# A change to a kernel

A Trainium2 kernel in Tile. Each change is traced through the code before it is run; then its result is given, and at the end why.

## The inputs

The reference program's inputs, by name, type and shape:

~~~text
x: float32 [128, 128, 2048]
itok_B_0_15: int32 [128]
itok_B_8_3872: int32 [128]
L0_cond_weights: float32 [16, 128, 128]
L1_cond_log_dt: float32 [128]
L1_cond_C: float32 [128, 64, 2]
L1_cond_log_A_real: float32 [128, 64]
L1_cond_A_imag: float32 [128, 64]
L1_cond_D: float32 [128]
~~~

## The kernel

This version passes the check below.

~~~python
import math
from contextlib import ExitStack, nullcontext
import concourse.bass as bass
import concourse.tile as tile
from concourse import mybir
from concourse.masks import make_identity
F32 = mybir.dt.float32
FR = mybir.dt.float32r
I32 = mybir.dt.int32
U8 = mybir.dt.uint8
AF = mybir.ActivationFunctionType
ALU = mybir.AluOpType
PSUM = bass.MemoryType.PSUM
DRAM = bass.MemoryType.DRAM
P = 128
NB = 128
T = 2048
SEGS = (4, 4)
NSEG = len(SEGS)
HG = 8
NPIECE = 16
NREP = 32
FILL = (3, 3)
PRIO = 200
PACE = 4
GEN1 = 5
PINS = "av"
SWAP = [k ^ 1 for k in range(32)]
NST = 64
SEG0 = [2 * P * sum(SEGS[:k]) for k in range(NSEG)]
MAGIC = 12582912.0
LOG2E = 1.4426950408889634
LN2_HI = 0.693359375
LN2_LO = -2.12194440e-4
def _inv2pi():
    v = 1.0 / (2.0 * math.pi)
    c1 = math.floor(v * 2**14) / 2**14
    c2 = math.floor((v - c1) * 2**26) / 2**26
    return c1, c2, v - c1 - c2
C1, C2, C3 = _inv2pi()
def _body(ctx, tc, x, cond, lens, w0, log_dt, cmat, log_ar, a_im, dvec, out):
    nc = tc.nc
    H = P
    const = ctx.enter_context(tc.tile_pool(name="const", bufs=1))
    dram = ctx.enter_context(tc.tile_pool(name="dram", bufs=1, space=DRAM))
    ps_y = ctx.enter_context(tc.tile_pool(name="ps_y", bufs=1, space=PSUM))
    ps_u = ctx.enter_context(tc.tile_pool(name="ps_u", bufs=2, space=PSUM))
    ps_a = ctx.enter_context(tc.tile_pool(name="ps_a", bufs=4, space=PSUM))
    xin_pool = ctx.enter_context(tc.tile_pool(name="xin", bufs=3))
    wb_pool = ctx.enter_context(tc.tile_pool(name="wb", bufs=4))
    xt_d = [dram.tile([H, P, n, P], F32, name=f"xt{s}") for s, n in enumerate(2 * m for m in SEGS)]
    kp_d = dram.tile([H, 383], F32, name="kp_d")
    rep_d = [dram.tile([NREP, HG, 383], F32, name=f"rep{g}") for g in range(H // HG)]
    tab_d = dram.tile([H // HG, P, 6, HG * 16], F32, name="tab_d")
    car_d = [dram.tile([H, P, NB], F32, name=f"car{s}") for s in range(NSEG - 1)]
    ident = const.tile([P, P], F32, name="ident")
    make_identity(nc, ident)
    lr = const.tile([P, H], F32, name="lr")
    li = const.tile([P, H], F32, name="li")
    mask = [const.tile([P, 2, m, NB], U8, name=f"mask{s}") for s, m in enumerate(SEGS)]
    gidx = const.tile([1, NB], I32, name="gidx")
    wsb = const.tile([P, 16, P], F32, name="wsb")
    def bcast(src, n):
        return bass.AP(tensor=src.tensor, offset=src.offset, ap=[[0, P], [1, n]])
    pinned = [False]
    picks = []
    def pin(ins):
        return tc.keep_in_program_order(ins) if pinned[0] else ins
    def dma(*args):
        return pin(nc.sync.dma_start(*args))
    def mm(*args, **kw):
        return pin(nc.tensor.matmul(*args, **kw))
    def tr(*args):
        return pin(nc.tensor.transpose(*args))
    def acopy(*args):
        return pina(nc.scalar.copy(*args))
    def vec(op, *args):
        return pinv(getattr(nc.vector, op)(*args))
    def pina(ins):
        return tc.keep_in_program_order(ins) if pinned[0] and "a" in PINS else ins
    def pinv(ins):
        return tc.keep_in_program_order(ins) if pinned[0] and "v" in PINS else ins
    class First:
        def __init__(self, s, pools):
            self.s, self.pools = s, pools
            self.nch = 2 * SEGS[s]
            self.bs = P // self.nch
            self.ng = NB // self.bs
            self.banks = self.nch // 4
            self.xb = 8 // self.nch
            self.n = NB * self.banks
            self.at = 0
            self.fetched = 0
            self.xi, self.wb = {}, {}
            self.stage = None
        def fetch(self):
            s, b0 = self.s, self.fetched * self.xb
            if b0 >= NB:
                return
            assert self.fetched <= (self.at // self.banks) // self.xb + 2
            self.fetched += 1
            ts = self.nch * P
            xi = xin_pool.tile([P, self.xb, ts], F32, tag="xi", name=f"xi{s}_{b0}")
            dma(xi, x[b0 : b0 + self.xb, :, SEG0[s] : SEG0[s] + ts].rearrange("b c t -> c b t"))
            for k in range(self.xb):
                b = b0 + k
                wb = wb_pool.tile([P, P], F32, tag="wb", name=f"wb{s}_{b}")
                with tc.issue_after(picks[-4].ins) if len(picks) >= 4 else nullcontext():
                    at = nc.gpsimd.value_load(gidx[0:1, b : b + 1], min_val=0, max_val=15 * P)
                    picks.append(
                        pin(nc.gpsimd.tensor_copy(wb, wsb.rearrange("p k d -> p (k d)")[:, bass.ds(at, P)]))
                    )
                self.xi[b], self.wb[b] = xi[:, k], wb
        def unit(self, ahead=2):
            b, half = divmod(self.at, self.banks)
            g, bi = divmod(b, self.bs)
            if bi == 0 and half == 0:
                self.stage = self.pools[g % len(self.pools)].tile([P, H, self.nch, self.bs], F32, tag="stage", name=f"stage{self.s}_{g}")
            while self.fetched <= b // self.xb + ahead and self.fetched * self.xb < NB:
                self.fetch()
            ps = ps_a.tile([P, 4, P], F32, tag="aux", name=f"l0_{self.s}_{b}_{half}")
            for k in range(4):
                c = half * 4 + k
                mm(ps[:, k, :], self.xi[b][:, c * P : (c + 1) * P], self.wb[b], start=True, stop=True)
            acopy(self.stage[:, :, half * 4 : half * 4 + 4, bi].rearrange("p d c -> p c d"), ps)
            self.at += 1
            if bi == self.bs - 1 and half == self.banks - 1:
                stores.extend((self.s, g, self.stage, k) for k in range(NPIECE))
    stores = []
    def store():
        if stores:
            s, g, stage, k = stores.pop(0)
            q = H // NPIECE
            hs = slice(k * q, (k + 1) * q)
            dma(
                xt_d[s][hs, :, g, :].rearrange("h t n -> t h n"),
                stage[:, hs].rearrange("p h c b -> p h (c b)"),
            )
    def prep(pool, tabp):
        v = nc.vector
        def small(name, w=NST, dt=F32, tag=None):
            return pool.tile([P, w], dt, tag=tag or name, name=name)
        nc.sync.dma_start(wsb, w0.rearrange("k c d -> c k d"))
        v.tensor_tensor(wsb, wsb, ident[:, None, :].to_broadcast([P, 16, P]), ALU.add)
        nc.sync.dma_start(gidx, cond.rearrange("(o b) -> o b", o=1))
        v.tensor_scalar(gidx, gidx, P, None, ALU.mult)
        yield
        lni = small("ci2", NB, I32)
        nc.sync.dma_start(lni, bcast(lens, NB))
        lnf = small("lnf", NB)
        v.tensor_copy(lnf, lni)
        ti = small("ti", T // P, I32)
        nc.gpsimd.iota(ti, [[P, T // P]], base=0, channel_multiplier=1)
        tf = small("tf", T // P)
        v.tensor_copy(tf, ti)
        for s in range(NSEG):
            for c in range(2 * SEGS[s]):
                k = SEG0[s] // P + c
                v.tensor_scalar(mask[s][:, c % 2, c // 2, :], lnf, tf[:, k : k + 1], None, ALU.is_gt)
        yield
        ldt = small("ldt", 1)
        nc.sync.dma_start(ldt, log_dt.rearrange("(h o) -> h o", o=1))
        cc = small("cc", 2 * NST)
        nc.sync.dma_start(cc, cmat.rearrange("h n r -> h (n r)"))
        la = small("la")
        nc.sync.dma_start(la, log_ar)
        ai = small("ai")
        nc.sync.dma_start(ai, a_im)
        def exp_parts(xv, w, tag):
            n, r, u = (pool.tile([P, 16 * NST], F32, tag="b4", bufs=6, name=f"e{k}_{tag}")[:, :w] for k in range(3))
            v.tensor_scalar(r, xv, -87.0, 88.0, ALU.max, ALU.min)
            v.tensor_scalar(n, r, LOG2E, MAGIC, ALU.mult, ALU.add)
            v.tensor_scalar(n, n, -MAGIC, None, ALU.add)
            v.scalar_tensor_tensor(r, n, -LN2_HI, r, ALU.mult, ALU.add)
            v.scalar_tensor_tensor(r, n, -LN2_LO, r, ALU.mult, ALU.add)
            v.tensor_scalar(u, r, 1.0 / 5040, None, ALU.mult)
            for k in (720, 120, 24, 6, 2):
                v.scalar_tensor_tensor(u, u, 1.0 / k, r, ALU.add, ALU.mult)
            v.scalar_tensor_tensor(r, u, 1.0, r, ALU.add, ALU.mult)
            sc = pool.tile([P, 16 * NST], I32, tag="b4", bufs=6, name=f"i_{tag}")
            v.tensor_scalar(sc[:, :w], n, 127.0, 8388608.0, ALU.add, ALU.mult)
            return r, sc[:, :w].bitcast(F32)
        def rnd(dst, src, grid=1.0):
            v.tensor_scalar(dst, src, MAGIC * grid, None, ALU.add)
            v.tensor_scalar(dst, dst, -MAGIC * grid, None, ALU.add)
        dt = small("dt", 1)
        p_, s_ = exp_parts(ldt, 1, "dt")
        v.scalar_tensor_tensor(dt, p_, 1.0, s_, ALU.add, ALU.mult)
        ea = small("ea")
        p_, s_ = exp_parts(la, NST, "la")
        v.scalar_tensor_tensor(ea, p_, 1.0, s_, ALU.add, ALU.mult)
        re = small("re")
        v.tensor_scalar(re, ea, dt[:, 0:1], -1.0, ALU.mult, ALU.mult)
        th = small("th")
        v.tensor_scalar(th, ai, dt[:, 0:1], None, ALU.mult)
        yield
        th1r = small("th1", NST, FR)
        v.tensor_copy(th1r, th)
        th1 = th1r.bitcast(F32)
        th2 = small("th2")
        v.tensor_sub(th2, th, th1)
        a0 = small("a0")
        a1 = small("a1")
        a2 = small("a2")
        fhi = small("fhi")
        flo = small("flo")
        v.tensor_scalar(a0, th1, C1, None, ALU.mult)
        rnd(a1, a0)
        v.tensor_sub(a0, a0, a1)
        v.tensor_scalar(a1, th2, C1, None, ALU.mult)
        v.scalar_tensor_tensor(a1, th1, C2, a1, ALU.mult, ALU.add)
        v.tensor_scalar(a2, th2, C2, None, ALU.mult)
        v.scalar_tensor_tensor(a2, th, C3, a2, ALU.mult, ALU.add)
        v.tensor_add(fhi, a0, a1)
        rnd(fhi, fhi, 2.0**-12)
        v.tensor_sub(a0, a0, fhi)
        v.tensor_add(a0, a0, a1)
        v.tensor_add(flo, a0, a2)
        yield
        NP9 = 9 * NST
        ang = pool.tile([P, 2, NP9], F32, tag="ang", name="ang")
        g = ang[:, 0, :]
        q = ang[:, 1, :]
        for k in range(9):
            v.tensor_scalar(g[:, k * NST : (k + 1) * NST], fhi, float(2**k), None, ALU.mult)
        rnd(q, g)
        v.tensor_sub(g, g, q)
        for k in range(9):
            gk = g[:, k * NST : (k + 1) * NST]
            v.scalar_tensor_tensor(gk, flo, float(2**k), gk, ALU.mult, ALU.add)
        rnd(q, g)
        v.tensor_sub(g, g, q)
        v.tensor_scalar(q, g, 0.25, None, ALU.add)
        tmp = pool.tile([P, 16 * NST], F32, tag="b4", bufs=6, name="tmp9")[:, :NP9]
        rnd(tmp, q)
        v.tensor_sub(q, q, tmp)
        v.tensor_scalar(ang, ang, 2.0 * math.pi, None, ALU.mult)
        v.tensor_scalar(ang, ang, -3.1415925, 3.1415925, ALU.max, ALU.min)
        yield
        sh = small("sh")
        nc.scalar.activation(sh, g[:, :NST], AF.Sin, scale=0.5)
        nc.scalar.activation(ang, ang, AF.Sin)
        sn, cs = g, q
        rem = pool.tile([P, 16 * NST], F32, tag="b4", bufs=6, name="rem")[:, :NP9]
        for k in range(9):
            v.tensor_scalar(rem[:, k * NST : (k + 1) * NST], re, float(2**k), None, ALU.mult)
        p_, s_ = exp_parts(rem, NP9, "mag")
        er = small("er")
        v.tensor_scalar(a0, s_[:, :NST], -1.0, None, ALU.add)
        v.tensor_mul(a1, p_[:, :NST], s_[:, :NST])
        v.tensor_add(a0, a0, a1)
        v.tensor_mul(a0, a0, cs[:, :NST])
        v.tensor_mul(a1, sh, sh)
        v.scalar_tensor_tensor(er, a1, -2.0, a0, ALU.mult, ALU.add)
        v.scalar_tensor_tensor(rem, p_, 1.0, s_, ALU.add, ALU.mult)
        v.tensor_mul(sn, sn, rem)
        v.tensor_mul(cs, cs, rem)
        yield
        def pw(k):
            return cs[:, k * NST : (k + 1) * NST], sn[:, k * NST : (k + 1) * NST]
        ccv = cc.rearrange("p (n r) -> p n r", r=2)
        c0, c1 = ccv[:, :, 0], ccv[:, :, 1]
        ei = pw(0)[1]
        nr, ni, csr, csi, cpr = (
            small(n, tag=t) for n, t in (("nr", "th"), ("ni", "th2"), ("csr", "flo"), ("csi", "la"), ("cpr", "re"))
        )
        cpi = small("cpi")
        v.tensor_mul(nr, c0, er)
        v.tensor_mul(a0, c1, ei)
        v.tensor_sub(nr, nr, a0)
        v.tensor_mul(ni, c0, ei)
        v.tensor_mul(a0, c1, er)
        v.tensor_add(ni, ni, a0)
        den = small("den", tag="fhi")
        v.tensor_mul(den, ea, ea)
        v.tensor_mul(a0, ai, ai)
        v.tensor_add(den, den, a0)
        v.tensor_mul(csr, ni, ai)
        v.tensor_mul(a0, nr, ea)
        v.tensor_sub(csr, csr, a0)
        v.tensor_mul(csi, ni, ea)
        v.tensor_mul(a0, nr, ai)
        v.tensor_add(csi, csi, a0)
        v.tensor_scalar(csi, csi, -1.0, None, ALU.mult)
        v.reciprocal(a1, den)
        v.tensor_mul(csr, csr, a1)
        v.tensor_mul(csi, csi, a1)
        yield
        def cmul(o_r, o_i, x_r, x_i, y_r, y_i, t):
            v.tensor_mul(o_r, x_r, y_r)
            v.tensor_mul(t, x_i, y_i)
            v.tensor_sub(o_r, o_r, t)
            v.tensor_mul(o_i, x_r, y_i)
            v.tensor_mul(t, x_i, y_r)
            v.tensor_add(o_i, o_i, t)
        l1r, l1i = pw(0)
        cmul(cpr, cpi, csr, csi, l1r, l1i, a0)
        gr, gi, hr, hi, zr, zi = (pool.tile([P, 16, NST], F32, tag="b4", bufs=6, name=f"pw{k}") for k in range(6))
        def scratch():
            return pool.tile([P, 8, NST], F32, tag="t2", name="ctmp")
        def cmul16(o, x, y):
            y = [a[:, None, :].to_broadcast([P, 8, NST]) for a in y]
            ctmp = scratch()
            for k in range(2):
                c = slice(8 * k, 8 * k + 8)
                cmul(o[0][:, c], o[1][:, c], x[0][:, c], x[1][:, c], *y, ctmp)
        def powers(o_r, o_i, k0):
            ctmp = scratch()
            v.memset(o_r[:, 0, :], 1.0)
            v.memset(o_i[:, 0, :], 0.0)
            b_r, b_i = pw(k0)
            v.tensor_copy(o_r[:, 1, :], b_r)
            v.tensor_copy(o_i[:, 1, :], b_i)
            for lev in range(1, 4):
                n = 2**lev
                b_r, b_i = (a[:, None, :].to_broadcast([P, n, NST]) for a in pw(k0 + lev))
                cmul(o_r[:, n : 2 * n, :], o_i[:, n : 2 * n, :], o_r[:, :n, :], o_i[:, :n, :],
                     b_r, b_i, ctmp[:, :n, :])
        powers(gr, gi, 0)
        yield
        powers(hr, hi, 4)
        yield
        def emit_table(idx, rows, name):
            tab = tabp.tile([P, H, 16], F32, tag="tab", name=f"tab_{name}")
            for qd in range(4):
                asm = pool.tile([P, 4, NST, 2], F32, tag="t2", name=f"asm_{name}_{qd}")
                for r, (src, f) in enumerate(rows):
                    v.tensor_scalar(asm[:, :, :, r], src[:, qd * 4 : qd * 4 + 4, :], f, None, ALU.mult)
                pt = ps_y.tile([P, 4, H], F32, tag=f"y{qd % 2}", name=f"pt_{name}_{qd}")
                for k in range(4):
                    nc.tensor.transpose(pt[:, k, :], asm[:, k].rearrange("p n r -> p (n r)"), ident)
                nc.scalar.copy(tab[:, :, qd * 4 : qd * 4 + 4].rearrange("p h k -> p k h"), pt)
                yield tab
            if idx is not None:
                nc.sync.dma_start(
                    tab_d[:, :, idx, :].rearrange("g p n -> p g n"),
                    tab.rearrange("p (g h) k -> p g (h k)", h=HG),
                )
        def run_table(holder, *args):
            for tab in emit_table(*args):
                holder[0] = tab
                yield
        hold = [None]
        yield from run_table(hold, 4, ((hr, 2.0), (hi, -2.0)), "a1c")
        a1c = hold[0]
        cmul16((zr, zi), (gr, gi), (csr, csi))
        yield
        yield from run_table(hold, None, ((zr, 1.0), (zi, 1.0)), "cg")
        cg = hold[0]
        zt = pool.tile([P, 127], F32, tag="zt", name="zt")
        v.memset(zt, 0.0)
        nc.sync.dma_start(kp_d[:, 0:127], zt)
        d1 = pool.tile([1, H], F32, tag="d1", name="d1")
        nc.sync.dma_start(d1, dvec.rearrange("(o h) -> o h", o=1))
        v.tensor_scalar(d1, d1, 1.0, None, ALU.add)
        for q4 in range(4):
            kp = ps_u.tile([16, 32, 16], F32, tag="u", name=f"kp{q4}")
            hq = slice(q4 * 32, q4 * 32 + 32)
            for k in range(32):
                h = q4 * 32 + k
                nc.tensor.matmul(kp[:, k, :], a1c[:, h, :], cg[:, h, :], start=True, stop=True)
            ksb = pool.tile([16, 32, 16], F32, tag="t2", name=f"ksb{q4}")
            nc.scalar.copy(ksb, kp)
            v.tensor_add(ksb[0:1, :, 0], ksb[0:1, :, 0], d1[:, hq])
            nc.sync.dma_start(kp_d[hq, 127:383].rearrange("h (i j) -> i h j", j=16), ksb)
            yield
        cmul16((zr, zi), (hr, hi), (cpr, cpi))
        yield
        yield from run_table(hold, 0, ((gr, 1.0), (gr, 1.0)), "gr")
        yield from run_table(hold, 1, ((gi, 1.0), (gi, 1.0)), "gi")
        yield from run_table(hold, 2, ((zr, 1.0), (zi, 1.0)), "a1b")
        yield from run_table(hold, 3, ((zi, -1.0), (zr, 1.0)), "a2b")
        yield from run_table(hold, 5, ((hi, -2.0), (hr, -2.0)), "a2c")
        asm = pool.tile([P, 4, NST, 2], F32, tag="t2", name="asm_l")
        b_r, b_i = pw(8)
        for r in range(2):
            v.tensor_copy(asm[:, 0, :, r], b_r)
            v.tensor_scalar(asm[:, 1, :, r], b_i, 2.0 * r - 1.0, None, ALU.mult)
        pt = ps_y.tile([P, 4, H], F32, tag="y0", name="pt_l")
        for k in range(2):
            nc.tensor.transpose(pt[:, k, :], asm[:, k].rearrange("p n r -> p (n r)"), ident)
        nc.scalar.copy(lr, pt[:, 0, :])
        nc.scalar.copy(li, pt[:, 1, :])
        yield
    stage_pool = ctx.enter_context(tc.tile_pool(name="stage", bufs=1))
    with ExitStack() as st:
        stage_pool0 = st.enter_context(tc.tile_pool(name="stage0", bufs=1))
        prep_pool = st.enter_context(tc.tile_pool(name="prep", bufs=1))
        tab_pool = st.enter_context(tc.tile_pool(name="tabp", bufs=2))
        gen = prep(prep_pool, tab_pool)
        next(gen)
        first = First(0, (stage_pool0, stage_pool))
        done = False
        for k in range(first.n):
            first.unit()
            store()
            if k % PACE == 0 and not done and next(gen, 0) == 0:
                done = True
        for _ in gen:
            pass
        for _ in range(2):
            store()
    with ExitStack() as st:
        xs_pool = st.enter_context(tc.tile_pool(name="xs", bufs=3))
        s_pool = st.enter_context(tc.tile_pool(name="st", bufs=2))
        xr_pool = st.enter_context(tc.tile_pool(name="xr", bufs=3))
        o_pool = st.enter_context(tc.tile_pool(name="o", bufs=2))
        w_pool = st.enter_context(tc.tile_pool(name="wts", bufs=2))
        g_pool = st.enter_context(tc.tile_pool(name="gen", bufs=1))
        units = [(s, h) for s in range(NSEG) for h in range(H)]
        U = {}
        def w_load(s, h0):
            if s == 0 and h0 % HG == 0:
                dma(
                    rep_d[h0 // HG],
                    bass.AP(tensor=kp_d[0:1, 0:1].tensor, offset=kp_d[h0 : h0 + 1, 0:1].offset,
                            ap=[[0, NREP], [383, HG], [1, 383]]),
                )
            if h0 % HG == 0:
                tabs = w_pool.tile([P, 6, HG, 16], F32, tag="tabs", name=f"tabs{s}_{h0}")
                dma(tabs.rearrange("p a h k -> p a (h k)"), tab_d[h0 // HG])
                U["tabs"] = tabs
            traw = g_pool.tile([P, 2, 256], F32, tag="traw", bufs=2, name=f"traw{s}_{h0}")
            for q in range(0, P, NREP):
                r0 = rep_d[h0 // HG][0:1, h0 % HG : h0 % HG + 1, 127 - q : 128 - q]
                dma(
                    traw[q : q + NREP],
                    bass.AP(tensor=r0.tensor, offset=r0.offset, ap=[[HG * 383 - 1, NREP], [383, 2], [1, 256]]),
                )
            U[(s, h0, "l")] = (U["tabs"], traw)
        def w_gen(s, h0):
            tabs, traw = U[(s, h0, "l")]
            k0 = h0 % HG
            tmp = g_pool.tile([P, 2, 16, 16], F32, tag="gtmp", name=f"gtmp{s}_{h0}")
            d3 = [P, 16, 16]
            made = []
            for a1, a2, rev, name in ((2, 3, True, "bt"), (4, 5, False, "cr")):
                o = g_pool.tile([P, 2, 16, 16], F32, tag=name, name=f"{name}{s}_{h0}")
                made.append(o)
                if name == "cr":
                    U[(s, h0, "g")] = (traw, *made)
                for k in range(2):
                    x1, x2, g1, g2 = (tabs[:, i, k0 + k, :] for i in (a1, a2, 0, 1))
                    if rev:
                        x1, x2, g1, g2 = (a[:, ::-1] for a in (x1, x2, g1, g2))
                    i1, i2 = (a[:, :, None].to_broadcast(d3) for a in (x1, x2))
                    j1, j2 = (a[:, None, :].to_broadcast(d3) for a in (g1, g2))
                    yield pin(nc.gpsimd.tensor_tensor(o[:, k], i1, j1, ALU.mult))
                    yield pin(nc.gpsimd.tensor_tensor(tmp[:, k], i2, j2, ALU.mult))
                yield pin(nc.gpsimd.tensor_tensor(o, o, tmp, ALU.add))
        gens = []
        def gen_some(k):
            while gens and k > 0:
                if next(gens[0], None) is None:
                    gens.pop(0)
                else:
                    k -= 1
        def w_parts(s, h0, name, shape, src):
            hi = w_pool.tile(shape, FR, tag=name + "h", name=f"{name}h{s}_{h0}")
            acopy(hi, src)
            lo = w_pool.tile(shape, FR, tag=name + "l", name=f"{name}l{s}_{h0}")
            for k in range(2):
                w = U.setdefault((s, h0 + k, "w"), {})
                w[name + "h"], w[name + "l"] = hi[:, k], lo[:, k]
            return lambda: vec("tensor_sub", lo, src, hi.bitcast(F32))
        def w_split_b(s, h0):
            bt = U[(s, h0, "g")][1]
            pb = ps_a.tile([P, 2, 2, P], F32, tag="aux", name=f"pb{s}_{h0}")
            for k in range(2):
                for half in range(2):
                    tr(pb[:, k, half, :], bt[:, k, half * 8 : half * 8 + 8, :].rearrange("p i j -> p (i j)"), ident)
            los.append(w_parts(s, h0, "b", [P, 2, 2, P], pb))
        def w_split_tc(s, h0):
            traw, bt, cr = U.pop((s, h0, "g"))
            U.pop((s, h0, "l"))
            los.append(w_parts(s, h0, "t", [P, 2, 256], traw))
            los.append(w_parts(s, h0, "c", [P, 2, 256], cr.rearrange("p h i j -> p h (i j)")))
        los = []
        def w_split_lo():
            if los:
                return los.pop(0)()
        def load(u):
            s, h = u
            nch = 2 * SEGS[s]
            xr = xr_pool.tile([P, nch, P], F32, tag="xr", name=f"xr{s}_{h}")
            dma(xr, xt_d[s][h])
            U[(*u, "xr")] = xr
        def carry_load(u):
            s, h = u
            sr = s_pool.tile([P, SEGS[s], NB], F32, tag="sr", bufs=3, name=f"sr{s}_{h}")
            if s > 0:
                dma(sr[:, 0, :], car_d[s - 1][h])
            U[(*u, "sr")] = sr
        def split_x(u):
            s, h = u
            m = SEGS[s]
            bs = P // (2 * m)
            xr = U.pop((*u, "xr")).rearrange("p g (c r b) -> p g c r b", r=2, b=bs)
            xp = xs_pool.tile([P, 2, m, NB], F32, tag="xp", bufs=4, name=f"xp{s}_{h}")
            for r in range(2):
                acopy(
                    xp[:, r].rearrange("p c (g b) -> p c g b", b=bs),
                    xr[:, :, :, r, :].rearrange("p g c b -> p c g b"),
                )
            U[(*u, "x")] = xp
        def split_h(u):
            s, h = u
            xp = U[(*u, "x")]
            xh = xs_pool.tile([P, 2, SEGS[s] * NB], FR, tag="xh", name=f"xh{s}_{h}")
            for r in range(2):
                acopy(xh[:, r], xp[:, r].rearrange("p c b -> p (c b)"))
            U[(*u, "x")] = (xp, xh)
        def split_lo(u):
            s, h = u
            xp, xh = U[(*u, "x")]
            xl = xs_pool.tile([P, 2, SEGS[s] * NB], FR, tag="xl", name=f"xl{s}_{h}")
            U[(*u, "x")] = (xp, xh, xl)
            for r in range(2):
                yield vec("tensor_sub", xl[:, r], xp[:, r].rearrange("p c b -> p (c b)"), xh[:, r].bitcast(F32))
        def bmm(u):
            w = U[(*u, "w")]
            xp, xh, xl = U[(*u, "x")]
            pu = ps_u.tile([P, SEGS[u[0]], NB], F32, tag="u", name=f"u{u[0]}_{u[1]}")
            puf = pu.rearrange("p c b -> p (c b)")
            ops = [(w["bh"], xh), (w["bh"], xl), (w["bl"], xh)]
            k = 0
            for r in range(2):
                for a, b in ops:
                    mm(puf, a[:, r, :], b[:, r, :], start=k == 0, stop=k == 5, skip_group_check=True)
                    k += 1
            U[(*u, "u")] = pu
        def chain(u, k, fill=lambda: None):
            s, h = u
            last = k == SEGS[s] - 1
            if k >= SEGS[s] or (last and s == NSEG - 1):
                return
            pu, sr = U[(*u, "u")], U[(*u, "sr")]
            dst = sr[:, k + 1, :] if not last else s_pool.tile([P, NB], F32, tag="co", bufs=3, name=f"co{s}_{h}")
            if s == 0 and k == 0:
                acopy(dst, pu[:, k, :])
            else:
                sw = s_pool.tile([P, NB], F32, tag="sw", name=f"sw{s}_{h}_{k}")
                vec("stream_shuffle", sw, sr[:, k, :], SWAP)
                vec("scalar_tensor_tensor", dst, sr[:, k, :], lr[:, h : h + 1], pu[:, k, :], ALU.mult, ALU.add)
                fill()
                vec("scalar_tensor_tensor", dst, sw, li[:, h : h + 1], dst, ALU.mult, ALU.add)
                fill()
            if last:
                U[(*u, "co")] = dst
        def carry_store(u):
            s, h = u
            co = U.pop((*u, "co"), None)
            if co is not None:
                dma(car_d[s][h], co)
        def ssplit(u):
            s, h = u
            m = SEGS[s]
            sr = U[(*u, "sr")]
            k0 = 1 if s == 0 else 0
            sh = s_pool.tile([P, m, NB], FR, tag="sh", name=f"sh{s}_{h}")
            sl = s_pool.tile([P, m, NB], FR, tag="sl", name=f"sl{s}_{h}")
            acopy(sh[:, k0:], sr[:, k0:])
            pin(nc.gpsimd.tensor_sub(sl[:, k0:], sr[:, k0:], sh[:, k0:].bitcast(F32)))
            U[(*u, "s")] = (sh, sl, k0)
        def tmm(u, part):
            w = U[(*u, "w")]
            xp, xh, xl = U[(*u, "x")]
            if part == 0:
                U[(*u, "y")] = tuple(
                    ps_y.tile([P, SEGS[u[0]], NB], F32, tag=f"y{r}", name=f"y{r}_{u[0]}_{u[1]}") for r in range(2)
                )
            dst, c, r, start = ((0, 0, 0, True), (1, 1, 0, True), (1, 0, 1, False))[part]
            d = U[(*u, "y")][dst].rearrange("p c b -> p (c b)")
            for k, (a, b) in enumerate(((w["th"], xh), (w["th"], xl), (w["tl"], xh))):
                mm(d, a[:, c * P : (c + 1) * P], b[:, r, :], start=start and k == 0, stop=False, skip_group_check=True)
        def cmm(u, par):
            w = U[(*u, "w")]
            sh, sl, k0 = U[(*u, "s")]
            d = U[(*u, "y")][par][:, k0:].rearrange("p c b -> p (c b)")
            for k, (a, b) in enumerate(((w["ch"], sh), (w["ch"], sl), (w["cl"], sh))):
                mm(d, a[:, par * P : (par + 1) * P], b[:, k0:].rearrange("p c b -> p (c b)"),
                   start=False, stop=k == 2, skip_group_check=True)
        def merge(u, par):
            xp = U[(*u, "x")][0]
            vec("copy_predicated", xp[:, par], mask[u[0]][:, par], U[(*u, "y")][par])
        def outz(u, part):
            s, h = u
            nch = 2 * SEGS[s]
            if part >= nch // 2:
                return
            xp = U[(*u, "x")][0]
            if part == 0:
                U[(*u, "o")] = o_pool.tile([P, nch, P], F32, tag="o", name=f"o{s}_{h}")
            if part % 2 == 0:
                U[(*u, "z")] = ps_a.tile([P, 4, P], F32, tag="aux", name=f"z{s}_{h}_{part}")
            o, z = U[(*u, "o")], U[(*u, "z")]
            for k in range(2):
                c = 2 * part + k
                tr(z[:, c % 4, :], xp[:, c % 2, c // 2, :], ident)
            if part % 2 == 1:
                acopy(o[:, part * 2 - 2 : part * 2 + 2, :], z)
        def out_store(u):
            s, h = u
            o = U[(*u, "o")]
            dma(out[:, h, SEG0[s] : SEG0[s] + 2 * P * SEGS[s]], o.rearrange("p c t -> p (c t)"))
            for key in ("w", "x", "u", "sr", "s", "y", "o", "z"):
                U.pop((*u, key), None)
        n = len(units)
        def at(i, f, *args):
            if 0 <= i < n:
                f(units[i], *args)
        def pair(i, f):
            if 0 <= i < n and units[i][1] % 2 == 0:
                f(*units[i])
        pinned[0] = True
        for i in (0, 2):
            pair(i, w_load)
        gens.append(w_gen(0, 0))
        gen_some(99)
        for i in range(4):
            at(i, load)
        for i in range(3):
            at(i, carry_load)
            at(i, split_x)
            at(i, split_h)
        for i in range(2):
            for _ in split_lo(units[i]):
                pass
        pair(0, w_split_b)
        pair(0, w_split_tc)
        for _ in range(3):
            w_split_lo()
        pair(4, w_load)
        gens.append(w_gen(0, 2))
        gen_some(99)
        at(0, bmm)
        for k in range(4):
            at(0, chain, k)
        at(0, ssplit)
        first = None
        for i, u in enumerate(units):
            s, h = u
            if h == 0 and s + 1 < NSEG:
                first = First(s + 1, (stage_pool,))
                period = (H - 8) // first.ng
            todo = 0
            if first is not None:
                g, ph = divmod(h, period)
                if g < first.ng:
                    nf = FILL[s]
                    np_ = period - nf
                    if ph < np_:
                        want = NPIECE - (NPIECE * (ph + 1)) // np_
                        while len(stores) > want:
                            store()
                        if ph == np_ - 1:
                            while first.fetched * first.xb < min(NB, first.at // first.banks + 3 * first.xb):
                                first.fetch()
                    else:
                        ph -= np_
                        todo = (32 * (ph + 1)) // nf - (32 * ph) // nf
                else:
                    store()
                    store()
            else:
                store()
                store()
            def l0(left):
                nonlocal todo
                want = (todo_all * left) // 7
                while todo > want:
                    first.unit()
                    todo -= 1
            todo_all = todo
            at(i + 4, load)
            at(i - 1, carry_store)
            at(i - 2, out_store)
            at(i + 3, carry_load)
            at(i - 1, merge, 1)
            at(i + 1, bmm)
            xlo = split_lo(units[i + 2]) if i + 2 < n else iter(())
            def lo_x():
                next(xlo, None)
            def steps(k, *between):
                todo = list(between)
                at(i + 1, chain, k, lambda: todo.pop(0)() if todo else None)
                while todo:
                    todo.pop(0)()
            l0(6)
            steps(0, *[w_split_lo] * (2 if h % 2 else 0))
            at(i, tmm, 0)
            at(i - 1, outz, 0)
            l0(5)
            pair(i + 2, w_split_b)
            pair(i + 4, lambda *u: gens.append(w_gen(*u)))
            gen_some(GEN1)
            steps(1, lo_x, *[w_split_lo] * (0 if h % 2 else 1))
            at(i, tmm, 1)
            at(i - 1, outz, 1)
            l0(4)
            pair(i + 2, w_split_tc)
            pair(i + 5, w_load)
            at(i, tmm, 2)
            at(i - 1, outz, 2)
            l0(3)
            at(i, cmm, 0)
            at(i - 1, outz, 3)
            if s == 0:
                steps(2, lo_x)
                steps(3, lambda: at(i, merge, 0))
            else:
                steps(2, lo_x, lambda: at(i, merge, 0))
                steps(3)
            at(i + 3, split_x)
            at(i + 1, ssplit)
            at(i + 3, split_h)
            l0(2)
            at(i, cmm, 1)
            gen_some(5 - GEN1)
            l0(1)
            l0(0)
            if h == H - 1 and first is not None:
                assert first.at == first.n
                first = None
        at(n - 1, merge, 1)
        for part in range(4):
            at(n - 1, outz, part)
        at(n - 2, out_store)
        at(n - 1, out_store)
_INS = ["x", "itok_B_0_15", "itok_B_8_3872", "L0_cond_weights", "L1_cond_log_dt", "L1_cond_C",
        "L1_cond_log_A_real", "L1_cond_A_imag", "L1_cond_D"]
def kernel(**inputs):
    import numpy as np
    import concourse.bacc as bacc
    from concourse.bass_utils import run_bass_kernel_spmd
    nc = bacc.Bacc("TRN2", target_bir_lowering=False, num_devices=1)
    arrays, args = {}, []
    for name in _INS:
        a = np.ascontiguousarray(inputs[name])
        arrays[f"in_{name}"] = a
        args.append(nc.dram_tensor(f"in_{name}", a.shape, mybir.dt.from_np(a.dtype), kind="ExternalInput").ap())
    args.append(nc.dram_tensor("out_0", (NB, P, T), F32, kind="ExternalOutput").ap())
    with ExitStack() as es:
        tc = es.enter_context(tile.TileContext(nc))
        with ExitStack() as ctx:
            _body(ctx, tc, *args)
    r = run_bass_kernel_spmd(nc, [arrays], core_ids=[0])
    return r.results[0]["out_0"]
~~~

## The check

Each version is built for the chip and then run in the instruction-level simulator with its race detector on. The run must end, and the outputs must be finite and agree with the reference within bounds. A version can fail by a data race, a semaphore race, a deadlock, NaN or inf, wrong values, a read of memory that it has not written, or a refusal by the build. The simulator fills memory that was never written with NaN and refuses most reads of bytes that still belong to an earlier tile. Tile gives a tile its slot at its first write; tiles of one tag take their slots in the order in which the code first writes them, while other ready work may be reordered; a deadlock over slots is found when the kernel is built. The race detector takes semaphore waits and drains, with what follows from them, as order. Queue order serves between TensorE's matmuls and transposes, except in the row-tile case below; on another engine it does not order a compute instruction's write after an earlier compute instruction's read, whatever the distance. It also counts as data races, when nothing orders them, two engines on one PSUM bank and 32-partition quadrant, reads included; two matmuls from different row tiles of one tiling mode into one bank and quadrant; and two Pool instructions in which different Q7 cores both read or both write the same 16 partitions, the cores being counted from each operand's start partition. A wait on an engine's compute instruction covers its earlier compute instructions. Most reads of SBUF or PSUM bytes last written under another tensor's name are refused, padding included.

## Change 1, to the kernel above

~~~diff
--- before.py
+++ after.py
@@ -23,6 +23,7 @@
 FILL = (3, 3)
 PRIO = 200
 PACE = 4
+AHEAD = (3, 4)
 GEN1 = 5
 PINS = "av"
 SWAP = [k ^ 1 for k in range(32)]
@@ -46,8 +47,7 @@
     ps_y = ctx.enter_context(tc.tile_pool(name="ps_y", bufs=1, space=PSUM))
     ps_u = ctx.enter_context(tc.tile_pool(name="ps_u", bufs=2, space=PSUM))
     ps_a = ctx.enter_context(tc.tile_pool(name="ps_a", bufs=4, space=PSUM))
-    xin_pool = ctx.enter_context(tc.tile_pool(name="xin", bufs=3))
-    wb_pool = ctx.enter_context(tc.tile_pool(name="wb", bufs=4))
+    wb_pool = ctx.enter_context(tc.tile_pool(name="wb", bufs=6))
     xt_d = [dram.tile([H, P, n, P], F32, name=f"xt{s}") for s, n in enumerate(2 * m for m in SEGS)]
     kp_d = dram.tile([H, 383], F32, name="kp_d")
     rep_d = [dram.tile([NREP, HG, 383], F32, name=f"rep{g}") for g in range(H // HG)]
@@ -64,8 +64,13 @@
         return bass.AP(tensor=src.tensor, offset=src.offset, ap=[[0, P], [1, n]])
     pinned = [False]
     picks = []
+    pooled = []
     def pin(ins):
         return tc.keep_in_program_order(ins) if pinned[0] else ins
+    def gps(op, *args):
+        ins = pin(getattr(nc.gpsimd, op)(*args))
+        pooled.append(ins)
+        return ins
     def dma(*args):
         return pin(nc.sync.dma_start(*args))
     def mm(*args, **kw):
@@ -81,8 +86,8 @@
     def pinv(ins):
         return tc.keep_in_program_order(ins) if pinned[0] and "v" in PINS else ins
     class First:
-        def __init__(self, s, pools):
-            self.s, self.pools = s, pools
+        def __init__(self, s, xin_pool, ahead, pools):
+            self.s, self.xin_pool, self.ahead, self.pools = s, xin_pool, ahead, pools
             self.nch = 2 * SEGS[s]
             self.bs = P // self.nch
             self.ng = NB // self.bs
@@ -97,26 +102,27 @@
             s, b0 = self.s, self.fetched * self.xb
             if b0 >= NB:
                 return
-            assert self.fetched <= (self.at // self.banks) // self.xb + 2
+            assert self.room()
             self.fetched += 1
             ts = self.nch * P
-            xi = xin_pool.tile([P, self.xb, ts], F32, tag="xi", name=f"xi{s}_{b0}")
+            xi = self.xin_pool.tile([P, self.xb, ts], F32, tag="xi", name=f"xi{s}_{b0}")
             dma(xi, x[b0 : b0 + self.xb, :, SEG0[s] : SEG0[s] + ts].rearrange("b c t -> c b t"))
             for k in range(self.xb):
                 b = b0 + k
                 wb = wb_pool.tile([P, P], F32, tag="wb", name=f"wb{s}_{b}")
-                with tc.issue_after(picks[-4].ins) if len(picks) >= 4 else nullcontext():
+                back = pooled[-1:] if pinned[0] else picks[-4:-3]
+                with tc.issue_after(back[0].ins) if back else nullcontext():
                     at = nc.gpsimd.value_load(gidx[0:1, b : b + 1], min_val=0, max_val=15 * P)
-                    picks.append(
-                        pin(nc.gpsimd.tensor_copy(wb, wsb.rearrange("p k d -> p (k d)")[:, bass.ds(at, P)]))
-                    )
+                    picks.append(gps("tensor_copy", wb, wsb.rearrange("p k d -> p (k d)")[:, bass.ds(at, P)]))
                 self.xi[b], self.wb[b] = xi[:, k], wb
-        def unit(self, ahead=2):
+        def room(self):
+            return self.fetched <= (self.at // self.banks) // self.xb + self.ahead - 1
+        def unit(self):
             b, half = divmod(self.at, self.banks)
             g, bi = divmod(b, self.bs)
             if bi == 0 and half == 0:
                 self.stage = self.pools[g % len(self.pools)].tile([P, H, self.nch, self.bs], F32, tag="stage", name=f"stage{self.s}_{g}")
-            while self.fetched <= b // self.xb + ahead and self.fetched * self.xb < NB:
+            while self.fetched <= b // self.xb + self.ahead - 1 and self.fetched * self.xb < NB:
                 self.fetch()
             ps = ps_a.tile([P, 4, P], F32, tag="aux", name=f"l0_{self.s}_{b}_{half}")
             for k in range(4):
@@ -140,10 +146,12 @@
         v = nc.vector
         def small(name, w=NST, dt=F32, tag=None):
             return pool.tile([P, w], dt, tag=tag or name, name=name)
-        nc.sync.dma_start(wsb, w0.rearrange("k c d -> c k d"))
-        v.tensor_tensor(wsb, wsb, ident[:, None, :].to_broadcast([P, 16, P]), ALU.add)
         nc.sync.dma_start(gidx, cond.rearrange("(o b) -> o b", o=1))
+        for k in (slice(0, 8), slice(8, 16)):
+            nc.sync.dma_start(wsb[:, k], w0[k].rearrange("k c d -> c k d"))
         v.tensor_scalar(gidx, gidx, P, None, ALU.mult)
+        for k in (slice(0, 8), slice(8, 16)):
+            v.tensor_tensor(wsb[:, k], wsb[:, k], ident[:, None, :].to_broadcast([P, 8, P]), ALU.add)
         yield
         lni = small("ci2", NB, I32)
         nc.sync.dma_start(lni, bcast(lens, NB))
@@ -347,7 +355,7 @@
         yield
         yield from run_table(hold, None, ((zr, 1.0), (zi, 1.0)), "cg")
         cg = hold[0]
-        zt = pool.tile([P, 127], F32, tag="zt", name="zt")
+        zt = pool.tile([P, 127], F32, tag="t2", name="zt")
         v.memset(zt, 0.0)
         nc.sync.dma_start(kp_d[:, 0:127], zt)
         d1 = pool.tile([1, H], F32, tag="d1", name="d1")
@@ -385,28 +393,30 @@
     stage_pool = ctx.enter_context(tc.tile_pool(name="stage", bufs=1))
     with ExitStack() as st:
         stage_pool0 = st.enter_context(tc.tile_pool(name="stage0", bufs=1))
+        xin_pool = st.enter_context(tc.tile_pool(name="xin", bufs=AHEAD[0]))
         prep_pool = st.enter_context(tc.tile_pool(name="prep", bufs=1))
         tab_pool = st.enter_context(tc.tile_pool(name="tabp", bufs=2))
         gen = prep(prep_pool, tab_pool)
         next(gen)
-        first = First(0, (stage_pool0, stage_pool))
+        first = First(0, xin_pool, AHEAD[0], (stage_pool0, stage_pool))
         done = False
         for k in range(first.n):
             first.unit()
-            store()
+            if k % 2:
+                store()
             if k % PACE == 0 and not done and next(gen, 0) == 0:
                 done = True
         for _ in gen:
             pass
-        for _ in range(2):
-            store()
+        store()
     with ExitStack() as st:
         xs_pool = st.enter_context(tc.tile_pool(name="xs", bufs=3))
         s_pool = st.enter_context(tc.tile_pool(name="st", bufs=2))
-        xr_pool = st.enter_context(tc.tile_pool(name="xr", bufs=3))
+        xr_pool = st.enter_context(tc.tile_pool(name="xr", bufs=2))
         o_pool = st.enter_context(tc.tile_pool(name="o", bufs=2))
         w_pool = st.enter_context(tc.tile_pool(name="wts", bufs=2))
         g_pool = st.enter_context(tc.tile_pool(name="gen", bufs=1))
+        xin_pool = st.enter_context(tc.tile_pool(name="xinb", bufs=AHEAD[1]))
         units = [(s, h) for s in range(NSEG) for h in range(H)]
         U = {}
         def w_load(s, h0):
@@ -445,9 +455,9 @@
                         x1, x2, g1, g2 = (a[:, ::-1] for a in (x1, x2, g1, g2))
                     i1, i2 = (a[:, :, None].to_broadcast(d3) for a in (x1, x2))
                     j1, j2 = (a[:, None, :].to_broadcast(d3) for a in (g1, g2))
-                    yield pin(nc.gpsimd.tensor_tensor(o[:, k], i1, j1, ALU.mult))
-                    yield pin(nc.gpsimd.tensor_tensor(tmp[:, k], i2, j2, ALU.mult))
-                yield pin(nc.gpsimd.tensor_tensor(o, o, tmp, ALU.add))
+                    yield gps("tensor_tensor", o[:, k], i1, j1, ALU.mult)
+                    yield gps("tensor_tensor", tmp[:, k], i2, j2, ALU.mult)
+                yield gps("tensor_tensor", o, o, tmp, ALU.add)
         gens = []
         def gen_some(k):
             while gens and k > 0:
@@ -560,7 +570,7 @@
             sh = s_pool.tile([P, m, NB], FR, tag="sh", name=f"sh{s}_{h}")
             sl = s_pool.tile([P, m, NB], FR, tag="sl", name=f"sl{s}_{h}")
             acopy(sh[:, k0:], sr[:, k0:])
-            pin(nc.gpsimd.tensor_sub(sl[:, k0:], sr[:, k0:], sh[:, k0:].bitcast(F32)))
+            gps("tensor_sub", sl[:, k0:], sr[:, k0:], sh[:, k0:].bitcast(F32))
             U[(*u, "s")] = (sh, sl, k0)
         def tmm(u, part):
             w = U[(*u, "w")]
@@ -619,29 +629,32 @@
         gen_some(99)
         for i in range(4):
             at(i, load)
+        pair(0, w_split_b)
+        pair(0, w_split_tc)
         for i in range(3):
             at(i, carry_load)
             at(i, split_x)
             at(i, split_h)
-        for i in range(2):
-            for _ in split_lo(units[i]):
-                pass
-        pair(0, w_split_b)
-        pair(0, w_split_tc)
-        for _ in range(3):
-            w_split_lo()
+            if i < 2:
+                for _ in split_lo(units[i]):
+                    pass
+            if i == 0:
+                for _ in range(3):
+                    w_split_lo()
         pair(4, w_load)
         gens.append(w_gen(0, 2))
         gen_some(99)
         at(0, bmm)
-        for k in range(4):
+        for k in range(3):
             at(0, chain, k)
         at(0, ssplit)
+        at(1, bmm)
+        at(1, chain, 0)
         first = None
         for i, u in enumerate(units):
             s, h = u
             if h == 0 and s + 1 < NSEG:
-                first = First(s + 1, (stage_pool,))
+                first = First(s + 1, xin_pool, AHEAD[1], (stage_pool,))
                 period = (H - 8) // first.ng
             todo = 0
             if first is not None:
@@ -653,9 +666,8 @@
                         want = NPIECE - (NPIECE * (ph + 1)) // np_
                         while len(stores) > want:
                             store()
-                        if ph == np_ - 1:
-                            while first.fetched * first.xb < min(NB, first.at // first.banks + 3 * first.xb):
-                                first.fetch()
+                        if ph >= np_ - AHEAD[1] and first.room():
+                            first.fetch()
                     else:
                         ph -= np_
                         todo = (32 * (ph + 1)) // nf - (32 * ph) // nf
@@ -677,24 +689,27 @@
             at(i - 2, out_store)
             at(i + 3, carry_load)
             at(i - 1, merge, 1)
-            at(i + 1, bmm)
             xlo = split_lo(units[i + 2]) if i + 2 < n else iter(())
             def lo_x():
                 next(xlo, None)
-            def steps(k, *between):
+            def steps(j, k, *between):
                 todo = list(between)
-                at(i + 1, chain, k, lambda: todo.pop(0)() if todo else None)
+                at(j, chain, k, lambda: todo.pop(0)() if todo else None)
                 while todo:
                     todo.pop(0)()
             l0(6)
-            steps(0, *[w_split_lo] * (2 if h % 2 else 0))
+            los_now = [w_split_lo] * (2 if h % 2 else 0)
+            if s == 0:
+                steps(i, 3, *los_now)
+            else:
+                steps(i + 1, 0, *los_now)
             at(i, tmm, 0)
             at(i - 1, outz, 0)
             l0(5)
             pair(i + 2, w_split_b)
             pair(i + 4, lambda *u: gens.append(w_gen(*u)))
             gen_some(GEN1)
-            steps(1, lo_x, *[w_split_lo] * (0 if h % 2 else 1))
+            steps(i + 1, 1, lo_x, *[w_split_lo] * (0 if h % 2 else 1))
             at(i, tmm, 1)
             at(i - 1, outz, 1)
             l0(4)
@@ -705,20 +720,18 @@
             l0(3)
             at(i, cmm, 0)
             at(i - 1, outz, 3)
-            if s == 0:
-                steps(2, lo_x)
-                steps(3, lambda: at(i, merge, 0))
-            else:
-                steps(2, lo_x, lambda: at(i, merge, 0))
-                steps(3)
+            steps(i + 1, 2, lo_x, lambda: at(i, merge, 0))
             at(i + 3, split_x)
             at(i + 1, ssplit)
-            at(i + 3, split_h)
             l0(2)
             at(i, cmm, 1)
             gen_some(5 - GEN1)
             l0(1)
             l0(0)
+            at(i + 2, bmm)
+            if i + 2 < n and units[i + 2][0] == 0:
+                at(i + 2, chain, 0)
+            at(i + 3, split_h)
             if h == H - 1 and first is not None:
                 assert first.at == first.n
                 first = None
~~~

### Trace

**Step 1, the diff in order.**
- `AHEAD = (3, 4)` is new. The shared `xin` pool goes; `wb` grows from 4 to 6 slots.
- `pooled` and `gps()` record Pool instructions; `First` takes its own input pool and depth.
- `fetch` chooses its issue-order anchor from `pooled[-1:]` or `picks[-4:-3]`; `room()` replaces the literal bound.
- `wsb` loads and adds run in two halves; `zt` moves to tag `t2`.
- Phase 1 gets `xin` with 3 slots and stores every second unit. Phase 2 gets `xr` with 2 slots (was 3) and `xinb` with 4.
- `w_gen` and `ssplit` use `gps`.
- The prologue is reordered: `chain(0, 0..2)`, then `bmm(1)` and `chain(1, 0)`.
- Main loop: fetches are spread out, `bmm` moves to `i + 2` at the end, chain step 3 of unit `i` moves into iteration `i`, chain step 0 moves to `i + 2`, and `split_h` moves to the end.

**Step 2, SBUF in bytes per partition.**
Phase 1: const 12288, wb 6·512 = 3072, stage and stage0 65536 each, xin 3·4096 = 12288, tabp 16384. prep is b4 24576, ang 4608, t2 2048, small tiles about 6080, so 37312. The sum is 212416.
Phase 2: const, wb and stage 80896, xs 40960, st 16896, xr 8192, o 8192, wts 30720, gen 10240, xinb 16384. The sum is 212480.
The Trainium skill's SBUF page gives about 208 KiB usable, that is about 212,800. Both phases fit, by about 400 and about 300 bytes.

**Step 3, `wsb`, `gidx`, `zt`.**
The two DMAs write `wsb[:, 0:8]` and `wsb[:, 8:16]`, and the two adds cover the same halves, so all 16 rows are written before any pick. `gidx` is loaded and then scaled as before. `zt` takes 508 bytes of the 2048-byte `t2` slot; its `memset` and DMA come between `asm` users and `ksb`. Nothing is read after release.

**Step 4, fetch depth.**
Phase 1: `xb` = 8 // 8 = 1. At b = 0 the loop runs while `fetched <= 2`, giving three tiles for three slots; `room()` tests 2 <= 0 + 2 at the last. At b = 1 the fourth `xi` takes the slot of b = 0, already consumed.
Phase 2: `ng` = 8, `period` = 15, `np_` = 12, so ph 8 to 11 each fetch one: four tiles, four slots. At most four `wb` tiles are outstanding against 6 slots. In the pinned phase the anchor is the last Pool instruction, which is earlier in program order, so no cycle arises.

**Step 5, do stores come in time?**
Group g finishes at k = 32g + 31, an odd k, and its 16 pieces leave at odd k up to 32g + 61. Its stage slot is next written at k = 32g + 64. For group 7, one piece leaves at k = 255 and one after, which covers h < 16. In phase 2, 14 remain: `want` is 15, 14, 12, ... and reaches 0 at i = 11. `load(16)` comes at i = 12, and the `stage` slot is refilled from ph = 12. This closes.

**Step 6, `xr` with 2 slots.**
`load(i + 4)` reuses the slot of i + 2, whose `split_x(i + 2)` ran in iteration i − 1. In the prologue, loads 2 and 3 sit on the sync queue waiting for `split_x(0)` and `split_x(1)`. Those Activation copies need `xr0`, `xr1` and the earlier weight copies, whose tables and `traw` DMAs precede the loads. No later DMA is needed, so no deadlock appears there.

**Step 7, moved `bmm` and its operands.**
`bmm(i + 2)` needs `xl(i + 2)`. Its two halves come from `lo_x` in `steps(i + 1, 1, ...)` and `steps(i + 1, 2, ...)`, both earlier in iteration i. `xh(i + 2)` is from iteration i − 1. For even i, `bh` comes from `w_split_b` and `bl` from the single `w_split_lo` in step 1. `split_h(i + 3)` takes the `xh` slot of i after `tmm(i, 2)`.
`pu(i + 2)` takes the bank of `pu(i)`. For s = 0 its last reader, `chain(i, 3)`, opens iteration i; for s = 1 the readers ran in iteration i − 1. The dependency on the slot orders PE behind VectorE, so the bank is not shared in time.

**Step 8, does every unit get every chain step? First trips.**
Unit 0: steps 0, 1, 2 in the prologue, step 3 by `steps(i, 3, *los_now)` at i = 0. Unit 1: step 0 in the prologue, 1 and 2 at i = 0, step 3 at i = 1. Unit 2: step 0 at the end of i = 0. A middle unit, 60: step 0 at the end of i = 58, steps 1 and 2 at i = 59, step 3 at i = 60. Complete.

**Step 9, the boundary between segments.**
`units[127]` is (0, 127) and `units[128]` is (1, 0). Who runs `chain(128, 0)`?
- End of i = 126: `at(i + 2, bmm)` runs `bmm(128)`, but `if i + 2 < n and units[i + 2][0] == 0` tests 1 == 0, so the chain step is skipped.
- i = 127: `s` is 0, so the branch taken is `steps(i, 3, *los_now)`, for unit 127. The other branch, `steps(i + 1, 0, *los_now)`, would have served unit 128.
- i = 128: `s` is 1, and `steps(i + 1, 0, ...)` serves unit 129.

No other call passes k = 0 after the prologue, so `chain(128, 0)` never runs. Before the change, `steps(0, ...)` called `at(i + 1, chain, 0)` in every iteration and covered it.

**Step 10, what is read without it.**
`chain(128, 0)` is the only writer of `sr[:, 1, :]` for unit 128, through `dst = sr[:, k + 1, :]`. `carry_load(128)` writes only `sr[:, 0, :]`. At i = 127, `steps(i + 1, 1, ...)` calls `chain(128, 1)`, which runs `vec("stream_shuffle", sw, sr[:, 1, :], SWAP)` and a `scalar_tensor_tensor` on the same column.
The tag `sr` has 3 slots, so unit 128 reuses that of unit 125, and those 512 bytes were last written by `chain(125, 0)` under `sr0_125`. The read hits bytes of an earlier tile. `ssplit(128)` would read them too. No schedule supplies the write.

**Step 11, the remaining places.**
For s = 1, units 129 to 255 get step 0 in iterations 128 to 254; `carry_store(i − 1)` still follows `chain(i − 1, 3)`, unit 127 included. The `los` counts are 1 on even and 2 on odd iterations, as queued. `gps` keeps the same operands. These close.

**Step 12, weighing.**
Space is tight but fits, and no race or slot cycle was found. The missing chain step for unit 128 is certain on every schedule: a VectorE read of `sr1_0[:, 1, :]`, never written under that name, which the simulator is expected to refuse before wrong values could reach an output. The forecast is a failure by a stale or unwritten read.

Verdict before the run: it reads memory that it has not written, or goes out of bounds (chance of passing: 3 in 100).

### Result

The version read memory that it had not written, or went out of bounds.

~~~text
RuntimeError: Attempt to read data for sbuf tensor sr1_0_18751 (id: 2815) accessed memory that's potentially conflicting with
  - sr0_124_18387 (line 500, 
~~~

## Trying a fix

Steps 9 and 10 found it: `sr1_0` is unit 128, which misses `chain(128, 0)`. The message names `sr0_124`, not step 10's unit 125, because `carry_load(128)` writes before `chain(127, 0)` and so takes unit 124's slot. The message is cut after "line 500".

~~~diff
--- before.py
+++ after.py
@@ -730,5 +730,5 @@
             l0(0)
             at(i + 2, bmm)
-            if i + 2 < n and units[i + 2][0] == 0:
+            if i + 2 < n and (units[i + 2][0] == 0 or units[i + 2][1] == 0):
                 at(i + 2, chain, 0)
             at(i + 3, split_h)
~~~

At i = 126 the condition now admits unit 128, after `bmm(128)` and `carry_load(128)`, so column 1 is written before `chain(128, 1)`. Unit 129 and later units keep their single call. No tile or byte is added; three VectorE instructions wait only on earlier work. The remaining risk is a second fault in segment 1, which the refused read kept from running, though its slots and `los` counts close on recount. A pass is likely. Chance of passing: 88 in 100.

The patched version passed the check.

The pass confirms that unit 128's step 0 was the missing write and that segment 1 holds no second fault that this check finds; the patched version was not run on a chip. It cures the fault and keeps the whole change. For unit 128, step 0 follows `bmm` directly in program order; later units have `split_h`, `merge` and the loads and stores between the two, and odd iterations place `los` work inside step 0. The sentence "No tile or byte is added" is half wrong: the added call makes one more tile, `sw1_0_0`, but it uses the slots that tag `sw` already has, so no byte is added. No other unit misses a step.

## Why change 1 failed

The rule comes from the check: most reads of bytes last written under another tensor's name are refused. Before the change, `steps(0, ...)` called `at(i + 1, chain, 0)` in every iteration, whichever segment the next unit belonged to, so the boundary needed no case of its own. The refused read is likely the `stream_shuffle` in `chain(128, 1)`. By the code a chip would be harmed: stale state would enter the recurrence (not run).

The trace in hindsight. Step 9 decided it by following unit 128 through iterations 126, 127 and 128.

Step 10 is false in "reuses that of unit 125" and "under `sr0_125`": the first writes run 124, 125, 126, 128, 127, so that column was last written by `chain(124, 0)`. Step 4's "ph 8 to 11 each fetch one" holds only for the first group; later groups enter with `fetched` already 3 ahead, so `room()` allows one fetch.

Both space sums recount to 212416 and 212480. The patched version shows that space, the two `xr` slots and the other moved calls get through this check together.

To carry over. When a software-pipelined step is moved to a different lead for one segment only, list the iteration that runs it for each unit near the boundary, and see that there is exactly one. Derive slot reuse from the order of first writes, not from unit numbers.
